# A change to a kernel

A Trainium2 kernel in raw Bass. Each change is traced through the code before it is run; then its result is given, and at the end why.

## The inputs

The reference program's inputs, by name, type and shape:

~~~text
L0_attn_a_X: float32 [8, 512, 128]
L0_attn_a_w_qkv: float32 [128, 3072]
L0_attn_a_w_kvkv: float32 [128, 4096]
L0_attn_a_w_out: float32 [1024, 128]
L0_attn_a_b_out: float32 [128]
L0_attn_b_Wq: float32 [6, 128, 128]
L0_attn_b_bq: float32 [6, 128]
L0_attn_b_Wk: float32 [6, 128, 128]
L0_attn_b_bk: float32 [6, 128]
L0_attn_b_Wv: float32 [6, 128, 128]
L0_attn_b_bv: float32 [6, 128]
L0_attn_b_Wo: float32 [6, 128, 128]
L0_attn_b_bo: float32 [6, 128]
L0_attn_b_omega: float32 [6, 8, 8]
L0_attn_b_g1: float32 [6, 128]
L0_attn_b_be1: float32 [6, 128]
L0_attn_b_W1: float32 [6, 128, 512]
L0_attn_b_bf1: float32 [6, 512]
L0_attn_b_W2: float32 [6, 512, 128]
L0_attn_b_bf2: float32 [6, 128]
L0_attn_b_g2: float32 [6, 128]
L0_attn_b_be2: float32 [6, 128]
L0_ffn_gate_w: float32 [16, 128]
L0_ffn_expert_bias: float32 [16]
L0_ffn_w_gate: float32 [16, 128, 128]
L0_ffn_w_up: float32 [16, 128, 128]
L0_ffn_w_down: float32 [16, 128, 128]
L0_ffn_shared_gate_w: float32 [128, 128]
L0_ffn_shared_up_w: float32 [128, 128]
L0_ffn_shared_down_w: float32 [128, 128]
~~~

## The kernel

This version passes the check below. Parts that the changes do not touch are left out, as marked.

~~~python
from contextlib import ExitStack
import concourse.bass as bass
import concourse.mybir as mybir
import numpy as np
F32 = mybir.dt.float32
BF16 = mybir.dt.bfloat16
F32R = mybir.dt.float32r
ALU = mybir.AluOpType
ACT = mybir.ActivationFunctionType
AX = mybir.AxisListType
P = 128
TILES = 4
SEQ = TILES * P
LN_EPS = 1e-5
STAGES = ("a", "ffn", "b", "ffn")
def norm_block(nc, mem, groups, attention, tag, loads=None):
    with ExitStack() as ctx:
        def sb(name, shape, dt=F32):
            return ctx.enter_context(nc.sbuf_tensor(tag + name, shape, dt))
        def sem(name):
            return ctx.enter_context(nc.semaphore(tag + name))
# ... lines 22 to 35 left out
        with nc.Block() as block:
# ... lines 37 to 48 left out
            def _(dve):
                def statistics(g):
# ... lines 51 to 53 left out
                    at = slice(g * TILES, (g + 1) * TILES)
# ... lines 55 to 61 left out
                    nc.vector.tensor_scalar(var_eps[:, at], mean_var[:, at, 1], LN_EPS, None,
                                            ALU.add).then_inc(eps_done, 1)
# ... lines 64 to 82 left out
            def _(pool):
                if attention:
                    pool.wait_ge(consts, 1)
                for g in range(groups):
                    at = slice(g * TILES, (g + 1) * TILES)
# ... lines 88 to 90 left out
                    if attention:
# ... lines 92 to 96 left out
                        nc.gpsimd.tensor_tensor(x4, x4, mem["b_out4"][:], ALU.add).then_inc(biased, 1)
            if attention:
# ... lines 99 to 109 left out
                def _(act):
                    for g in range(groups):
                        act.wait_ge(turned, g + 1)
                        nc.scalar.copy(mem["xT"][:, g * SEQ:(g + 1) * SEQ], ps_t[g % 2][:]).then_inc(xT_done, 1)
def fills(plan, steps, bank):
    return sum(plan.FILLS[step].split().count(bank) for step in steps)
class Slot:
    def __init__(self, plan, steps, passed, slots, group, layer, parity, new_weights=False, build=None, final=False):
# ... lines 118 to 124 left out
        self.shift = 0 if steps is plan.LEAD else 1
# ... lines 126 to 129 left out
    def fill(self, bank, step):
        plan = self.plan
        n = sum(fills(plan, p, bank) for p in self.passed) + fills(plan, self.steps[:self.steps.index(step)], bank)
        return self.slots * fills(plan, plan.SLOT, bank) + n
def pipeline(e, plan, weights_in, weights_out, body, order=None):
    def run(slot, sequence):
        for step in slot.steps if order is None else [step for step in order if plan.joins(step, slot.steps)]:
            if step != "weights":
# ... lines 138 to 140 left out
    B, once = plan.B, [plan.LEAD, plan.FIRST]
    weights_in(0, None)
    run(Slot(plan, plan.LEAD, [], 0, 0, 0, 0, new_weights=True), {"in": 0, "next": 1})
    run(Slot(plan, plan.FIRST, once[:1], 0, 0, 0, 0), {"in": 1, "next": 2})
    def layer(l, final):
        g = l * B
        def slot(z, parity, **more):
            return Slot(plan, plan.SLOT, once, g + (z - 1), g + z, l, parity, **more)
        weights_out(l, slot(1, 1, final=final))
# ... lines 150 to 152 left out
        if final:
            run(Slot(plan, plan.TAIL, once, g + (B - 2), g + (B - 1), l, 1), {"out": B - 2})
            run(Slot(plan, plan.END, once + [plan.TAIL], g + (B - 2), g + B, l, 0), {"out": B - 1})
        else:
            run(slot(B - 1, 1, new_weights=True), {"in": 0, "next": 1, "out": B - 2})
            run(slot(B, 0), {"in": 1, "next": 2, "out": B - 1})
    for l in range(plan.LAYERS):
        layer(l, l == plan.LAYERS - 1)
# ... lines 161 to 171 stand in the diff
    BANKS = ["a0", "a1", "a2", "s0", "s1", "t0", "t1", "z"]
    WITH = dict(rot="Ys", scale="inc")
    END = "T3 W3 inv outs".split()
    FIRST = [step for step in SLOT if step not in ("T3", "W3", "inv", "outs")]
    TAIL = [step for step in SLOT if step[0] in "STWio" and step not in ("St", "inc")]
    def joins(self, step, steps):
        return self.WITH.get(step, step) in steps
def attention_block(nc, mem, ins, B):
    H, HD, EPS = 16, 64, 1e-8
    PAIRS = H // 2
    U = 2 * TILES
    D_MAJOR = dict(q=0, k=1, kk=2, vk=4)
# ... lines 184 to 186 left out
    with ExitStack() as ctx:
        def sb(name, shape, dt=F32):
            return ctx.enter_context(nc.sbuf_tensor("a_" + name, shape, dt))
        def sem(name):
            return ctx.enter_context(nc.semaphore("a_" + name))
        staged = sb("staged", [P, 6 * P])
        w_hi, w_lo = sb("w_hi", [P, 5 * P], F32R), sb("w_lo", [P, 5 * P], F32R)
        w_o = sb("w_o", [P, P])
        x_hi, x_lo = sb("x_hi", [P, SEQ], F32R), sb("x_lo", [P, SEQ], F32R)
        qv = sb("qv", [P, TILES, 2, P])
        kkT = sb("kkT", [P, SEQ])
        k_own, k_swap = sb("k_own", [P, SEQ]), sb("k_swap", [P, SEQ])
# ... lines 199 to 206 stand in the diff
        norm8 = sb("norm8", [P, U])
        tok = [sb(f"tok{i}", [P, TILES, 3 * P]) for i in range(2)]
        keys = [sb(f"keys{i}", [P, SEQ]) for i in range(2)]
        query = [sb(f"query{i}", [P, SEQ]) for i in range(2)]
        scale = [sb(f"scale{i}", [P, U]) for i in range(2)]
        neg_max = sb("neg_max", [P, U])
        shift = sb("shift", [P, U])
        row_sum = sb("row_sum", [P, U])
        inv_sum = sb("inv_sum", [P, U])
        prob = [[sb(f"prob{i}_{h}", [P, SEQ]) for h in range(2)] for i in range(2)]
        probT = [sb(f"probT{i}", [P, 2, SEQ]) for i in range(2)]
        inv_wide = sb("inv_wide", [P, U, HD])
        inv_rows = sb("inv_rows", [P, SEQ])
        headsT = sb("headsT", [P, SEQ])
        ps = {k: ctx.enter_context(nc.psum_tensor("a_" + k, [P, 512], F32)) for k in ("a2", "t0", "t1", "z")}
        ps_a = ctx.enter_context(nc.psum_tensor("a_a", [P, 2, 512], F32))
# ... lines 223 to 233 stand in the diff
        made_in, made_out, w_built, wrapped = sem("made_in"), sem("made_out"), sem("w_built"), sem("wrapped")
        def begin(e, names):
            for n in names.split():
                e.sem_inc(s[n], 1)
        def wait(e, name, slot, n):
            e.wait_ge(s[name], slot.of(PHASE[name]) * EVENTS[name] + (n + 1))
        def wait_filled(e, bank, slot, step):
            e.wait_ge(filled[bank], slot.fill(bank, step) + 2)
        def wait_emptied(e, bank, slot, step):
            e.wait_ge(emptied[bank], slot.fill(bank, step) + 2)
        def wait_free(e, bank, slot, step):
            e.wait_ge(emptied[bank], slot.fill(bank, step) + 1)
        def wait_staged(e, hp, slot, step=None):
            e.wait_ge(w_loaded, (hp + 1) * 16)
            if slot is not None:
                for bank in ("a0", "a1", "a2"):
                    e.wait_ge(filled[bank], slot.fill(bank, step or slot.steps[0]) + 1)
            e.nop(nofuse=True)
        def rows(h):
            return slice(h * HD, (h + 1) * HD)
        with nc.Block() as block:
            @block.sync
            def _(sp):
# ... lines 257 to 271 left out
                def body(step, slot, sequence):
                    if step == "P3":
                        wait_emptied(sp, "a0", slot, "P3")
                        swap(k_swap, k_own, s["k_swapped"])
                    elif step == "Ys":
                        wait_emptied(sp, "a0", slot, "Ys")
# ... lines 278 to 284 left out
            def _(pool):
# ... lines 286 to 293 left out
                def body(step, slot, sequence):
                    if step in ("X", "Xn"):
                        ahead = 2 * (step == "Xn")
                        if ahead:
                            wait_filled(pool, "a1", slot, "P3")
                            pool.nop(nofuse=True)
                        x_ = sequence_of(mem["xT"], sequence["in" if step == "X" else "next"])
                        nc.gpsimd.tensor_copy(x_hi[:], x_).then_inc(s["xcopy"], 1)
                        wait(pool, "xcopy", slot, ahead + 1)
                        pool.nop(nofuse=True)
                        nc.gpsimd.tensor_tensor(x_lo[:], x_, x_hi[:].bitcast(F32), ALU.subtract).then_inc(s["xcopy"], 1)
                    elif step == "W3":
                        wait(pool, "inv", slot, 1)
                        pool.nop(nofuse=True)
                        nc.gpsimd.tensor_copy(inv_wide[:], inv_sum[:].unsqueeze(2).broadcast_to([P, U, HD])
                                              ).then_inc(s["wide"], 1)
                    elif step == "P3":
                        wait(pool, "k_swapped", slot, 32)
                        pool.nop(nofuse=True)
                        nc.gpsimd.tensor_tensor(k_sin[:], k_swap[:], mem["sin_swap"][:], ALU.mult).then_inc(s["k_sind"], 1)
                        wait(pool, "k_sind", slot, 1)
                        wait(pool, "k_cosd", slot, 1)
                        pool.nop(nofuse=True)
                        nc.gpsimd.tensor_tensor(keys[slot.parity_in][:], k_cos[:], k_sin[:], ALU.add).then_inc(s["keys"], 1)
                    elif step == "inc":
                        wait_emptied(pool, "a2", slot, "inc")
                        pool.nop(nofuse=True)
                        nc.gpsimd.tensor_tensor(norm[:], norm2[:], mem["plus_half"][:, 0:U],
                                                ALU.pow).then_inc(s["pows"], 1)
                pipeline(pool, plan, weights_in, weights_out, body)
            @block.tensor
# ... lines 325 to 330 stand in the diff
                    pass
                def body(step, slot, sequence):
                    def free(bank):
                        wait_free(pe, bank, slot, step)
                    def ready(bank, of):
                        wait_emptied(pe, bank, slot, of)
                    def project(bank, operands, n=512):
                        free(bank)
# ... lines 339 to 341 left out
                        t.then_inc(filled[bank], 1)
                    def project_rows(bank, name):
                        at = D_MAJOR[name] * P
                        project(bank, lambda w, x: (w[:, at:at + P], x[:]))
                    def project_tokens(bank, c):
                        project(bank, lambda w, x: (x[:, c * P:(c + 1) * P], w[:, TOKEN_MAJOR]), 3 * P)
                    tokens = tok[slot.parity_in]
                    if step == "P0":
# ... lines 350 to 352 left out
                        wait(pe, "xcopy", slot, 2)
                        free("a0")
                        free("a1")
                        project_rows("a0", "q")
                        project_rows("a1", "vk")
                    elif step == "P1":
                        project_tokens("a2", 0)
                        project_tokens("a0", 1)
                    elif step == "P2":
                        project_tokens("a1", 2)
                        project_tokens("a2", 3)
# ... lines 364 to 384 stand in the diff
                        ready("a1", "P2")
                        ready("a2", "P2")
# ... lines 387 to 413 stand in the diff
                        for c in range(TILES):
                            for r in range(4):
                                at = c * P + 32 * r
                                t = nc.tensor.matmul(ps["a2"][32 * r:32 * (r + 1), 2 * c:2 * c + 2],
                                                     zk_upto[:, at:at + 32], mem["twos_own"][:], start=True, stop=True)
                        t.then_inc(filled["a2"], 1)
                    elif step == "inv":
                        pe.wait_ge(s["wide"], slot.of("out") + 2)
                        free("t0")
# ... lines 423 to 426 left out
                        t.then_inc(filled["t0"], 1)
                    elif step == "outs":
                        pe.wait_ge(emptied["z"], slot.fill("z", "inv") + 1)
                        pe.wait_ge(made_out, slot.layer + 2)
                        free("a2")
                        for c in range(TILES):
                            t = nc.tensor.matmul(ps["a2"][:, c * P:(c + 1) * P], headsT[:, c * P:(c + 1) * P],
                                                 w_o[:], start=True, stop=True)
                        t.then_inc(filled["a2"], 1)
                    elif step[0] == "S":
                        c = int(step[1])
                        if c == 0:
                            pe.wait_ge(s["keys"], slot.of("mix") + 2)
                            pe.wait_ge(s["query"], slot.of("mix") + 2)
                        own = slice(c * P, (c + 1) * P)
                        for h in range(2):
                            free(f"s{h}")
                        for h in range(2):
                            nc.tensor.matmul(ps[f"s{h}"][:, 0:(c + 1) * P], query[slot.parity][rows(h), own],
                                             keys[slot.parity][rows(h), 0:(c + 1) * P], start=True, stop=False)
                        for half in range(2):
                            for h in range(2):
                                t = nc.tensor.matmul(ps[f"s{h}"][:, c * P + half * HD:(c + 1) * P],
                                                     mem["ident16"][rows(h), half, :],
                                                     mem["future16"][rows(h), half, half * HD:P],
                                                     start=False, stop=half == 1)
                                if half:
                                    t.then_inc(filled[f"s{h}"], 1)
                    elif step[0] == "T":
# ... lines 456 to 458 left out
                        for h in range(2):
                            bank, at = banks[h % len(banks)], (h * n if len(banks) == 1 else 0)
                            wait_emptied(pe, f"s{h}", slot, f"S{c}") if c < TILES - 1 else wait_free(pe, f"s{h}", slot, "T3")
# ... lines 462 to 466 left out
                            if len(banks) == 2 or h == 1:
                                t.then_inc(filled[bank], 1)
                    elif step[0] == "W":
# ... lines 470 to 475 left out
                        for j in range(c + 1):
                            for h in range(2):
                                t = nc.tensor.matmul(ps["z"][rows(h), c * P:(c + 1) * P],
# ... lines 479 to 481 left out
                                                     skip_group_check=True)
                        if c == TILES - 1:
                            t.then_inc(filled["z"], 1)
                pipeline(pe, plan, weights_in, weights_out, body)
            @block.scalar
            def _(act):
                for k in plan.BANKS:
                    act.sem_inc(emptied[k], 1)
# ... lines 490 to 492 left out
                def weights_out(hp, slot):
                    wait_staged(act, hp, slot)
                    nc.scalar.copy(w_o[:], staged[:, 5 * P:6 * P]).then_inc(made_out, 1)
                    act.wait_ge(made_out, hp + 2)
                    act.nop(nofuse=True)
                def body(step, slot, sequence):
                    def full(bank):
                        wait_filled(act, bank, slot, step)
                    if step == "P0":
                        for n in range(2):
                            full(f"a{n}")
                            nc.scalar.copy(qv[:, :, n, :], ps[f"a{n}"].rearrange("p (c n) -> p c n", c=TILES)
                                           ).then_inc(emptied[f"a{n}"], 1)
                    elif step in ("P1", "P2"):
                        if step == "P1":
                            act.wait_ge(filled["z"], slot.fill("z", "P2") + 1)
                            act.nop(nofuse=True)
                        for n, bank in enumerate(plan.FILLS[step].split()):
                            full(bank)
                            nc.scalar.copy(tok[slot.parity_in][:, 2 * (step == "P2") + n, :],
                                           ps[bank][:, 0:3 * P]).then_inc(emptied[bank], 1)
                    elif step == "P3":
                        for dst, bank in ((k_own, "a0"), (kkT, "a1")):
                            full(bank)
                            nc.scalar.copy(dst[:], ps[bank]).then_inc(emptied[bank], 1)
# ... lines 518 to 525 stand in the diff
                    elif step[0] == "T":
                        c = int(step[1])
                        n, banks = (c + 1) * P, plan.FILLS[step].split()
                        for i, bank in enumerate(banks):
                            hs = slice(0, 2) if len(banks) == 1 else slice(i, i + 1)
                            full(bank)
                            nc.scalar.copy(probT[c % 2][:, hs, 0:n],
                                           ps[bank][:, 0:2 * n // len(banks)].rearrange("p (h n) -> p h n", n=n)
                                           ).then_inc(emptied[bank], 1)
                    elif step[0] == "S":
                        c = int(step[1])
                        wait(act, "shifts", slot, c + 1)
                        if c == 0:
                            act.wait_ge(s["inv"], slot.of("mix") + 1)
                            act.nop(nofuse=True)
                        for h in range(2):
                            k = 2 * c + h
                            nc.scalar.activation(prob[c % 2][h][:, 0:(c + 1) * P], ps[f"s{h}"][:, 0:(c + 1) * P],
                                                 ACT.Exp, bias=shift[:, k:k + 1], scale=scale[slot.parity][:, k:k + 1],
                                                 accum_out=row_sum[:, k:k + 1]).then_inc(emptied[f"s{h}"], 1)
                pipeline(act, plan, weights_in, weights_out, body, plan.ACT)
            @block.vector
# ... lines 548 to 554 stand in the diff
                    nc.vector.tensor_copy(w_hi[:], staged[:, 0:5 * P]).then_inc(w_built, 1)
                    dve.wait_ge(w_built, hp + 1)
                    nc.vector.tensor_tensor(w_lo[:], staged[:, 0:5 * P], w_hi[:].bitcast(F32),
                                            ALU.subtract).then_inc(made_in, 1)
                def weights_out(hp, slot):
                    pass
                def body(step, slot, sequence):
                    def full(bank):
                        wait_filled(dve, bank, slot, step)
# ... lines 564 to 591 stand in the diff
                                                     ALU.add).then_inc(s["zk_sums"], 1)
                    elif step == "inc":
                        full("a2")
                        nc.vector.tensor_scalar(norm2[:], ps["a2"][:, 0:U], float(HD * HD), 0.0,
                                                ALU.add, ALU.max).then_inc(emptied["a2"], 1)
                    elif step == "rot":
                        wait_emptied(dve, "a0", slot, "Ys")
                        nc.vector.tensor_tensor(y_cos[:], y_own[:], mem["cos2"][:], ALU.mult).then_inc(s["y_parts"], 1)
                        wait(dve, "y_swapped", slot, 32)
                        nc.vector.tensor_tensor(y_sin[:], y_swap[:], mem["sin_swap"][:], ALU.mult).then_inc(s["y_parts"], 1)
                        wait(dve, "y_parts", slot, 2)
                        nc.vector.tensor_tensor(query[slot.parity_in][:], y_cos[:], y_sin[:], ALU.add).then_inc(s["query"], 1)
                    elif step == "scale":
                        wait(dve, "pows", slot, 1)
                        nc.vector.tensor_scalar(norm8[:], norm[:], EPS, float(HD) ** 0.5,
                                                ALU.add, ALU.mult).then_inc(s["n8"], 1)
                        wait(dve, "n8", slot, 1)
                        nc.vector.reciprocal(scale[slot.parity_in][:], norm8[:]).then_inc(s["scales"], 1)
                        wait(dve, "scales", slot, 1)
                        dve.nop(nofuse=True)
                    elif step[0] == "S":
# ... lines 613 to 616 left out
                        nc.vector.tensor_reduce(neg_max[:, two], ps_s[:, :, 0:(c + 1) * P], AX.X, ALU.max,
                                                negate=True).then_inc(s["negs"], 1)
                        wait(dve, "negs", slot, c + 1)
                        nc.vector.tensor_tensor(shift[:, two], neg_max[:, two], scale[slot.parity][:, two],
                                                ALU.mult).then_inc(s["shifts"], 1)
                    elif step == "W3":
                        for h in range(2):
                            wait_free(dve, f"s{h}", slot, "T3")
                        nc.vector.reciprocal(inv_sum[:], row_sum[:]).then_inc(s["inv"], 1)
                    elif step == "inv":
                        wait_emptied(dve, "t0", slot, "inv")
                        dve.wait_ge(filled["z"], slot.fill("z", "inv") + 1)
                        nc.vector.tensor_tensor(headsT[:], ps["z"][:], inv_rows[:], ALU.mult).then_inc(emptied["z"], 1)
                    elif step == "outs":
                        full("a2")
                        x4 = sequence_of(mem["x"], sequence["out"])
                        nc.vector.tensor_tensor(x4, ps["a2"][:], x4, ALU.add).then_inc(emptied["a2"], 1)
                pipeline(dve, plan, weights_in, weights_out, body, plan.DVE)
class TransformerPlan:
    SLOT = ("turn att project values Wo mapq A1 mapk h1 keys weights F1 sums S0 F2 nums A0 S1").split()
    LEAD = "turn project values mapq mapk keys sums S0 A0 S1".split()
# ... lines 638 to 640 left out
    DVE = "values Wo Wo_norm mapk keys weights F1 sums S0 F2 nums F2_norm S1".split()
    WITH = dict(Wo_norm="Wo", F2_norm="F2")
    FILLS = dict(weights="", turn="w0", project="w1 w0", values="n1", mapq="s0 s1", mapk="s2 s3", keys="w0 w1", sums="w0",
                 S0="s0 s1 s2 s3", S1="s0 s1 s2 s3", A0="n0", A1="n1",
                 nums="w0 n1", att="n0", Wo="n0", h1="n0", F1="s0 s1 s2 s3", F2="w1")
    def joins(self, step, steps):
        return self.WITH.get(step, step) in steps
    BANKS = ["w0", "w1", "s0", "s1", "s2", "s3", "n0", "n1"]
def transformer_block(nc, mem, ins, B):
    L, H, D, FEAT, FT = 6, 16, 8, 16, 4
    V = D + 1
    EPS = 1e-6 * FEAT
    PAIR = 2 * V
    SPAN, SPANS = P // 2, 2 * TILES
# ... lines 655 to 658 left out
    with ExitStack() as ctx:
        def sb(name, shape, dt=F32):
            return ctx.enter_context(nc.sbuf_tensor("t_" + name, shape, dt))
        def sem(name):
            return ctx.enter_context(nc.semaphore("t_" + name))
# ... lines 664 to 672 left out
        rows = sb("rows", [P, 6, P])
# ... lines 674 to 692 left out
        inv = sb("inv", [P, 2, TILES, 8])
# ... lines 694 to 702 left out
        ps = {k: ctx.enter_context(nc.psum_tensor("t_" + k, [P, 512], F32)) for k in plan.BANKS}
        filled = {k: sem("filled_" + k) for k in plan.BANKS}
        emptied = {k: sem("emptied_" + k) for k in plan.BANKS}
# ... lines 706 to 715 left out
        with nc.Block() as block:
            @block.sync
            def _(sp):
# ... lines 719 to 726 left out
                sp.wait_ge(w_loaded, L * 16 * LOADS)
            def begin(e, names):
                for n in names.split():
                    e.sem_inc(s[n], B + 1 if n == "o_new" else 1)
            def wait_staged(e, l, slot, step=None):
                e.wait_ge(w_loaded, (l + 1) * (16 * LOADS))
                if slot is not None:
                    for bank in ("w0", "w1", "s2", "s3"):
                        e.wait_ge(filled[bank], slot.fill(bank, step or slot.steps[0]) + 1)
                e.nop(nofuse=True)
            def wait(e, name, slot, n):
                e.wait_ge(s[name], slot.of(PHASE[name]) * EVENTS[name] + (n + 1 + (B if name == "o_new" else 0)))
            def wait_filled(e, bank, slot, step, n=0):
                e.wait_ge(filled[bank], slot.fill(bank, step) + (n + 2))
            def wait_emptied(e, bank, slot, step, n=0):
                e.wait_ge(emptied[bank], slot.fill(bank, step) + (n + 2))
            def wait_free(e, bank, slot, step, n=0):
                e.wait_ge(emptied[bank], slot.fill(bank, step) + (n + 1))
# ... lines 745 to 747 left out
            def _(pool):
# ... lines 749 to 751 left out
                def weights_out(l, slot):
# ... lines 753 to 756 left out
                    nc.gpsimd.tensor_tensor(be1_bf2[:], next_rows[:, 3 * P:4 * P], next_rows[:, 4 * P:5 * P],
                                            ALU.add).then_inc(made_out["pool"], 1)
# ... lines 759 to 762 left out
                def body(step, slot, sequence):
                    if step == "Wo":
                        tokens = sequence_of(mem["o"], sequence["out"]).rearrange("p (c d) -> p c d", c=TILES)
                        nc.gpsimd.tensor_tensor(o_bias[:], tokens, row(0), ALU.add).then_inc(s["o_bias"], 1)
                    if step in ("Wo", "F2"):
                        k = ("Wo", "F2").index(step)
                        wait(pool, "eps", slot, k + 1)
                        nc.gpsimd.tensor_tensor(m["rstd"][:], m["var_eps"][:],
                                                mem["minus_half"][:, 0:TILES], ALU.pow).then_inc(s["rstd"], 1)
                        wait(pool, "xn", slot, TILES * (k + 1))
# ... lines 773 to 778 left out
                        wait(pool, "scaled", slot, k + 1)
                        pool.nop(nofuse=True)
                        nc.gpsimd.tensor_tensor(out, scaled[:], b, ALU.add).then_inc(s[name], 1)
# ... lines 782 to 784 left out
            def _(pe):
                for k in plan.BANKS:
                    pe.sem_inc(filled[k], 1)
# ... lines 788 to 793 left out
                def scores(slot, t, parity):
# ... lines 795 to 797 left out
                    for u in range(SPANS):
                        for r in range(4):
# ... lines 800 to 802 left out
                            if u == SPANS - 1:
                                mm.then_inc(filled[f"s{r}"], 1)
                def attend(slot, t, parity):
                    bank = f"n{t}"
                    if t == 0:
                        wait(pe, "v_pad", slot, 1)
                        wait(pe, "kv", slot, 2)
# ... lines 810 to 813 left out
                    for u in range(SPANS):
                        at = slice(u * SPAN, (u + 1) * SPAN)
# ... lines 816 to 820 left out
                        for r in range(4):
                            mm = nc.tensor.matmul(ps[bank][strip(r), at],
                                                  v_pad[:, u, 4 * t + r, :, :].rearrange("p h n -> p (h n)"),
                                                  mixed[t][r][:, u, :], start=u == 0, stop=u == SPANS - 1,
                                                  skip_group_check=True)
                    mm.then_inc(filled[bank], 1)
                def body(step, slot, sequence):
                    def free(bank, n=0):
                        wait_free(pe, bank, slot, step, n)
                    def ready(bank, of, n=0):
                        wait_emptied(pe, bank, slot, of, n)
                    if step == "turn":
                        wait(pe, "o_now", slot, 1)
# ... lines 834 to 836 left out
                        t.then_inc(filled["w0"], 1)
                    elif step == "project":
# ... lines 839 to 843 left out
                        for bank, n in (("w1", 0), ("w0", 1)):
                            free(bank)
                            nc.tensor.matmul(ps[bank][:], w_in[:, n, :], oT[:], start=True,
                                             stop=True).then_inc(filled[bank], 1)
                    elif step == "values":
# ... lines 849 to 852 left out
                        t.then_inc(filled["n1"], 1)
                    elif step in ("mapq", "mapk"):
                        j = ("mapq", "mapk").index(step)
                        ready(("w1", "w0")[j], "project")
                        for t_, bank in enumerate((("s0", "s1"), ("s2", "s3"))[j]):
                            free(bank)
                            nc.tensor.matmul(ps[bank][:], omega[:, chunk(t_)], proj[j][t_][:], start=True,
                                             stop=True).then_inc(filled[bank], 1)
                    elif step == "keys":
                        for t_, bank in enumerate(("w0", "w1")):
# ... lines 863 to 867 left out
                            t.then_inc(filled[bank], 1)
                    elif step == "sums":
                        wait(pe, "v_tok", slot, 1)
# ... lines 871 to 873 left out
                        for t_ in range(2):
                            for c in range(TILES):
                                n = 2 if c < TILES - 1 else 1
                                at = (t_ * (SPANS - 1) + 2 * c) * PAIR
# ... lines 878 to 883 left out
                        t.then_inc(filled["w0"], 1)
                    elif step == "S0":
                        wait(pe, "kz", slot, 2)
# ... lines 887 to 889 left out
                    elif step == "S1":
                        wait(pe, "kz", slot, 4)
# ... lines 892 to 896 left out
                    elif step == "nums":
                        for t_ in range(2):
                            wait_free(pe, f"n{t_}", slot, "nums")
                        for t_, bank in enumerate(("w0", "n1")):
# ... lines 901 to 903 left out
                            t.then_inc(filled[bank], 1)
                    elif step == "att":
# ... lines 906 to 910 left out
                        t.then_inc(filled["n0"], 1)
                    elif step == "Wo":
# ... lines 913 to 920 left out
                        t.then_inc(filled["n0"], 1)
# ... lines 922 to 944 left out
            def _(act):
# ... lines 946 to 967 left out
                def body(step, slot, sequence):
# ... lines 969 to 977 left out
                    elif step == "project":
                        for j, bank in enumerate(("w1", "w0")):
                            full(bank)
                            for t_ in range(2):
                                half = slice(64 * t_, 64 * t_ + 64)
# ... lines 983 to 1000 left out
                    elif step == "h1":
                        full("n0")
                        nc.scalar.activation(h1T[:], ps["n0"][:], ACT.Identity, bias=cols[:, 1:2],
                                             scale=cols[:, 0:1]).then_inc(emptied["n0"], 1)
# ... lines 1005 to 1014 left out
            def _(dve):
# ... lines 1016 to 1058 left out
                def body(step, slot, sequence):
# ... lines 1060 to 1084 left out
                    elif step == "sums":
# ... lines 1086 to 1088 left out
                        for c in range(1, TILES):
                            wait(dve, "k_sums", slot, c)
                            at = slice(2 * c, min(2 * c + 2, SPANS - 1))
# ... lines 1092 to 1175 left out
def moe_block(nc, mem, groups, tag):
# ... lines 1177 to 1179 left out
    with ExitStack() as ctx:
        def sb(name, shape, dt=F32):
            return ctx.enter_context(nc.sbuf_tensor(tag + name, shape, dt))
        def bank(name):
            return ctx.enter_context(nc.psum_tensor(tag + name, [P, 512], F32))
        def sem(name):
            return ctx.enter_context(nc.semaphore(tag + name))
# ... lines 1187 to 1223 left out
        with nc.Block() as block:
# ... lines 1225 to 1282 left out
            def _(act):
                for w, (hi, lo), at in STEPS:
                    nc.scalar.copy(hi[:, at], w[:, at]).then_inc(w_hi_done, 1)
                def copy_turned(g, parity):
                    act.wait_ge(turned, g + 1)
                    nc.scalar.copy(xT[:], ps_t[:]).then_inc(xT_done, 1)
                    nc.scalar.copy(x_hi[parity][:], ps_t[:]).then_inc(x_hi_done, 1)
# ... lines 1290 to 1315 left out
            def _(dve):
# ... lines 1317 to 1324 left out
                def normalise(g, piece):
# ... lines 1326 to 1328 left out
                    elif piece == 1:
# ... lines 1330 to 1334 left out
                        nc.vector.tensor_scalar(var_eps[:], mean_var[:, :, 1], LN_EPS, None,
                                                ALU.add).then_inc(eps_done, 1)
# ... lines 1337 to 1346 left out
                def choose(g, parity, piece):
                    done = g * ROUTE + 1
                    if piece == 0:
                        dve.wait_ge(score_done, g + 1)
                        nc.vector.tensor_tensor(select[:], score[:],
                                                mem["expert_bias"][:].unsqueeze(1).broadcast_to([P, TILES, E]),
                                                ALU.add).then_inc(route_step, 1)
# ... lines 1354 to 1364 left out
                    elif piece == 3:
# ... lines 1366 to 1370 left out
                        nc.vector.reduce_sum(total[:], picked[:], AX.X).then_inc(route_step, 1)
# ... lines 1372 to 1384 left out
                def work(g, parity):
# ... lines 1386 to 1420 left out
                    nc.vector.tensor_tensor(x_tile(g, 0, TILES), x_tile(g, 0, TILES),
                                            acc[:].rearrange("p c d -> p (c d)"), ALU.add).then_inc(group_done, 1)
# ... lines 1423 to 1426 left out
        mem = {}
# ... lines 1428 to 1480 left out
def lay_out(t):
# ... lines 1482 to 1489 left out
    HHD = t[f + "w_out"].shape[0]
    HD, pairs = 64, HHD // P
# ... lines 1492 to 1498 left out
    L = t[f + "Wq"].shape[0]
    a["t_sq"] = np.concatenate([t[f + n] for n in ("Wq", "Wk", "Wv", "Wo")], axis=2)
    a["t_w1"] = t[f + "W1"]
    a["t_w2"] = t[f + "W2"].reshape(L, -1, P, P).transpose(0, 2, 1, 3).reshape(L, P, -1)
    heads, _, at = feature_places()
    omega = np.zeros((L, P // 2, 2 * P), np.float32)
    for col in range(2 * P):
        row = heads[col] % 8 * 8
        omega[:, row:row + 8, col] = t[f + "omega"][:, :, at[col]]
    a["t_omega"] = omega
    columns = [t[f + n][:, :, None] for n in ("bq", "bk", "g1", "be1")]
    a["t_cols"] = np.concatenate(columns + [t[f + "bf1"].reshape(L, -1, P).transpose(0, 2, 1)], axis=2)
    a["t_rows"] = np.concatenate([t[f + n] for n in ("bv", "bo", "g1", "be1", "bf2", "g2", "be2")], axis=1)
    return a
def feature_places():
    col = np.arange(2 * P)
    half, strip, head, sign, m = col // P, col // 32 % 4, col // 16 % 2, 1 - 2 * (col // 8 % 2), col % 8
    return 8 * half + 2 * strip + head, sign, m
def tables(HD):
    f32 = np.float32
    i, j = np.arange(P)[:, None], np.arange(P)[None, :]
    freq = (f32(1.0) / f32(10000.0) ** (np.arange(0, HD, 2, dtype=f32) / f32(HD))).astype(f32)
    angle = np.repeat(np.arange(SEQ, dtype=f32)[:, None] * freq[None, :], 2, axis=1).T
    cos, sin = np.cos(angle).astype(f32), np.sin(angle).astype(f32)
    eye = np.eye(HD, dtype=f32) * f32(HD ** 0.5)
    sin_swap = sin.copy()
    sin_swap[0::2] *= -1
    ident, future = np.eye(P, dtype=f32), np.where(j > i, f32(-1e30), f32(0.0))
    bf16 = mybir.dt.np(BF16)
    key, query = i % (P // 2), j[:, :P // 2]
    heads, _, _ = feature_places()
    root = 8 ** -0.25
    squares = (np.arange(P)[:, None] - P // 2) // 8 == heads[None, :] % 8
    return {
        "upto": (key <= query).astype(f32),
        "half_norm": (squares * f32(-0.5 * root * root)).astype(f32),
        "own_head": (heads[:P, None] == np.arange(8 * 9)[None, :] // 9).astype(f32),
# ... lines 1536 to 1542 stand in the diff
    }
def kernel(**inputs):
    import concourse.bacc as bacc
    from concourse.bass_utils import run_bass_kernel_spmd
    t = {k: np.asarray(v) for k, v in inputs.items()}
    arrays = {k: np.ascontiguousarray(v) for k, v in lay_out(t).items()}
    nc = bacc.Bacc("TRN2", target_bir_lowering=False, num_devices=1)
    ins = {k: nc.dram_tensor("in_" + k, list(v.shape), mybir.dt.from_np(v.dtype), kind="ExternalInput").ap()
# ... lines 1551 to 1555 left out
~~~

## The check

Each version is built for the chip and then run in the instruction-level simulator with its race detector on. The run must end, and the outputs must be finite and agree with the reference within bounds. A version can fail by a data race, a semaphore race, a deadlock, NaN or inf, wrong values, a read of memory that it has not written, or a refusal by the build. The simulator fills memory that was never written with NaN and refuses most reads of bytes that still belong to an earlier tile.

## Change 1, to the kernel above

~~~diff
--- before.py
+++ after.py
@@ -161,11 +161,11 @@
 def sequence_of(tokens, z):
     return tokens[:, z * SEQ:(z + 1) * SEQ] if isinstance(z, int) else tokens[:, bass.ds(z * SEQ, SEQ)]
 class AttentionPlan:
-    SLOT = ("P0 T3 S0 P1 W3 inv P2 S1 L0 outs T0 P3 weights T1 St L1 Xn S2 W0 W1 Yi Ys T2 S3 W2 inc").split()
-    LEAD = "X P0 P1 P2 L0 P3 L1 Xn St Yi Ys inc".split()
+    SLOT = ("P0 T3 S0 P1 W3 inv P2 S1 L outs T0 P3 weights T1 St Xn S2 W0 Yi W1 Ys T2 S3 W2 inc").split()
+    LEAD = "X P0 P1 P2 L P3 Xn St Yi Ys inc".split()
     ACT = "P0 T3 S0 P1 inv P2 S1 T0 P3 T1 S2 Ys T2 S3".split()
-    DVE = "W3 S0 inv S1 L0 outs P3 weights St L1 S2 Ys S3 inc rot scale".split()
-    FILLS = dict(X="", Xn="", Yi="", P0="a0 a1", P1="a2 a0", P2="a1 a2", L0="a0 a1", P3="a0 a1", St="a2", L1="a0 a1",
+    DVE = "W3 S0 inv S1 L outs P3 weights St S2 Ys S3 inc rot scale".split()
+    FILLS = dict(X="", Xn="", Yi="", P0="a0 a1", P1="a2 a0", P2="a1 a2", L="a0 a1", P3="a0 a1", St="a2",
                  Ys="a0 a1", inc="a2", inv="t0", outs="a2", T0="t0", weights="", T1="t1", T2="t0 t1", T3="t0 t1",
                  **{f"S{c}": "s0 s1" for c in range(TILES)},
                  **{f"W{c}": "z" if c == TILES - 1 else "" for c in range(TILES)})
@@ -199,8 +199,8 @@
         k_cos, k_sin = sb("k_cos", [P, SEQ]), sb("k_sin", [P, SEQ])
         y_own, y_swap = sb("y_own", [P, SEQ]), sb("y_swap", [P, SEQ])
         y_cos, y_sin = sb("y_cos", [P, SEQ]), sb("y_sin", [P, SEQ])
-        state = sb("state", [P, TILES, HD])
-        lin = [sb(f"lin{h}", [P, TILES, 2, P]) for h in range(2)]
+        state = sb("state", [P, TILES, 2, HD])
+        lin = [sb(f"lin{h}", [P, TILES, 2, HD]) for h in range(2)]
         zk, zk_upto = sb("zk", [P, SEQ]), sb("zk_upto", [P, SEQ])
         norm2 = sb("norm2", [P, U])
         norm = sb("norm", [P, U])
@@ -223,11 +223,13 @@
         ps_s = ctx.enter_context(nc.psum_tensor("a_s", [P, 2, 512], F32))
         for n in range(2):
             ps[f"a{n}"], ps[f"s{n}"] = ps_a[:, n, :], ps_s[:, n, :]
-        yz = ps_a[:].rearrange("p b (c a n) -> p (b c) a n", c=2, a=2)
+        yz = ps_a[:].rearrange("p s (c a n) -> p s c a n", c=TILES, a=2)
+        def by_half(tokens):
+            return tokens[:].rearrange("p (c s n) -> p s c n", c=TILES, s=2)
         filled = {k: sem("filled_" + k) for k in plan.BANKS}
         emptied = {k: sem("emptied_" + k) for k in plan.BANKS}
         EVENTS = dict(xcopy=2, k_swapped=32, k_cosd=1, k_sind=1, keys=1, y_swapped=32, y_parts=2, query=1, zk=1, zk_sums=1,
-                      statec=2, pows=1, n8=1, scales=1, negs=4, shifts=4, inv=1, wide=1)
+                      statec=3, pows=1, n8=1, y_intra=1, scales=1, negs=4, shifts=4, inv=1, wide=1)
         PHASE = {n: "mix" if n in ("negs", "shifts") else "out" if n in ("inv", "wide") else "in" for n in EVENTS}
         s = {n: sem(n) for n in EVENTS}
         w_loaded, state_set = sem("w_loaded"), sem("state_set")
@@ -325,6 +327,7 @@
             def _(pe):
                 for k in plan.BANKS:
                     pe.sem_inc(filled[k], 1)
+                begin(pe, "y_intra")
                 def weights_in(hp, slot):
                     pass
                 def weights_out(hp, slot):
@@ -364,21 +367,20 @@
                     elif step == "P3":
                         project_rows("a0", "k")
                         project_rows("a1", "kk")
-                    elif step in ("L0", "L1"):
-                        half = int(step[1])
-                        if half == 0:
-                            ready("a0", "P0")
-                            ready("a1", "P0")
+                    elif step == "L":
                         for h in range(2):
-                            free(f"a{h}")
-                        for c in (2 * half, 2 * half + 1):
-                            for h in range(2):
-                                t = nc.tensor.matmul(ps[f"a{h}"][:, (c % 2) * 2 * P:(c % 2 + 1) * 2 * P],
-                                                     qv[rows(h), c, 1, :],
-                                                     qv[rows(h), c, :, :].rearrange("p a n -> p (a n)"),
-                                                     start=True, stop=True)
-                                if c % 2:
-                                    t.then_inc(filled[f"a{h}"], 1)
+                            ready(f"a{h}", "P0")
+                        for bank in ("a0", "a1"):
+                            free(bank)
+                        for c in range(TILES):
+                            for half in range(2):
+                                for h in range(2):
+                                    t = nc.tensor.matmul(ps[f"a{h}"][rows(half), c * P:(c + 1) * P]
+                                                         .rearrange("p (a n) -> p a n", a=2),
+                                                         qv[rows(h), c, 1, rows(half)], qv[rows(h), c, :, rows(half)],
+                                                         start=True, stop=True)
+                                    if c == TILES - 1 and half == 1:
+                                        t.then_inc(filled[f"a{h}"], 1)
                     elif step == "St":
                         ready("a2", "P1")
                         ready("a0", "P1")
@@ -387,27 +389,38 @@
                         free("a2")
                         for c in range(TILES - 1):
                             for h in range(2):
-                                t = nc.tensor.matmul(ps["a2"][rows(h), c * HD:(c + 1) * HD],
-                                                     tokens[:, c, 2 * P + h * HD:2 * P + (h + 1) * HD],
-                                                     tokens[:, c, h * HD:(h + 1) * HD], start=True, stop=True)
+                                nc.tensor.matmul(ps["a2"][rows(h), c * HD:(c + 1) * HD],
+                                                 tokens[:, c, 2 * P + h * HD:2 * P + (h + 1) * HD],
+                                                 tokens[:, c, h * HD:(h + 1) * HD], start=True, stop=True)
+                        for c in range(TILES):
+                            at = (TILES - 1 + c) * HD
+                            for h in range(2):
+                                t = nc.tensor.matmul(ps["a2"][rows(h), at:at + HD],
+                                                     tokens[rows(0), c, 2 * P + h * HD:2 * P + (h + 1) * HD],
+                                                     tokens[rows(0), c, h * HD:(h + 1) * HD], start=True, stop=True)
                         t.then_inc(filled["a2"], 1)
                     elif step == "Yi":
-                        for half in ("L0", "L1"):
-                            for h in range(2):
-                                ready(f"a{h}", half)
-                        for c in range(TILES):
-                            for h in range(2):
-                                nc.tensor.matmul(yz[rows(h), c, :, :], tokens[:, c, h * HD:(h + 1) * HD],
-                                                 lin[h][:, c, :, :], start=c % 2 == 0, stop=False, skip_group_check=True)
+                        for half in range(2):
+                            ready(f"a{half}", "P3")
+                        for c in range(TILES):
+                            for half in range(2):
+                                for h in range(2):
+                                    t = nc.tensor.matmul(yz[rows(h), half, c, :, :],
+                                                         tokens[rows(half), c, h * HD:(h + 1) * HD],
+                                                         lin[h][rows(half), c, :, :], start=c == 0, stop=False,
+                                                         skip_group_check=True)
+                        t.then_inc(s["y_intra"], 1)
                     elif step == "Ys":
                         ready("a2", "St")
+                        wait(pe, "y_intra", slot, 1)
                         pe.nop(nofuse=True)
-                        for c in range(TILES):
-                            for h in range(2):
-                                t = nc.tensor.matmul(yz[rows(h), c, :, :], state[rows(h), c, :], qv[rows(h), c, :, :],
-                                                     start=False, stop=c % 2 == 1, skip_group_check=True)
-                            if c % 2:
-                                t.then_inc(filled[f"a{c // 2}"], 1)
+                        for half in range(2):
+                            for c in range(TILES):
+                                for h in range(2):
+                                    t = nc.tensor.matmul(yz[rows(h), half, c, :, :], state[rows(h), c, half, :],
+                                                         qv[rows(h), c, :, rows(half)], start=False, stop=c == TILES - 1,
+                                                         skip_group_check=True)
+                            t.then_inc(filled[f"a{half}"], 1)
                     elif step == "inc":
                         wait(pe, "zk_sums", slot, 1)
                         free("a2")
@@ -518,8 +531,7 @@
                     elif step == "Ys":
                         full("a0")
                         full("a1")
-                        nc.scalar.copy(y_own[:].rearrange("p (c n) -> p c n", c=TILES), yz[:, :, 0, :]
-                                       ).then_inc(emptied["a0"], 1)
+                        nc.scalar.copy(by_half(y_own), yz[:, :, :, 0, :]).then_inc(emptied["a0"], 1)
                     elif step == "inv":
                         full("t0")
                         nc.scalar.copy(inv_rows[:], ps["t0"][:]).then_inc(emptied["t0"], 1)
@@ -548,7 +560,7 @@
             def _(dve):
                 dve.sem_inc(made_in, 1)
                 begin(dve, "k_cosd y_parts query zk zk_sums statec n8 scales negs shifts inv")
-                nc.vector.tensor_copy(state[:, 0, :], mem["state0"][:]).then_inc(state_set, 1)
+                nc.vector.tensor_copy(state[:, 0, 0, :], mem["state0"][:]).then_inc(state_set, 1)
                 dve.wait_ge(state_set, 1)
                 def weights_in(hp, slot):
                     wait_staged(dve, hp, slot, "weights")
@@ -564,28 +576,31 @@
                     if step == "P3":
                         wait_emptied(dve, "a0", slot, "P3")
                         nc.vector.tensor_tensor(k_cos[:], k_own[:], mem["cos2"][:], ALU.mult).then_inc(s["k_cosd"], 1)
-                    elif step in ("L0", "L1"):
-                        half = int(step[1])
+                    elif step == "L":
                         for h in range(2):
                             full(f"a{h}")
                             nc.vector.tensor_tensor(
-                                lin[h][:, 2 * half:2 * half + 2, :, :].rearrange("p c a n -> p c (a n)"),
-                                ps[f"a{h}"].rearrange("p (c n) -> p c n", c=2),
-                                mem["lin_mask"][:].unsqueeze(1).broadcast_to([P, 2, 2 * P]),
+                                lin[h][:].rearrange("p c a n -> p c (a n)"),
+                                ps[f"a{h}"].rearrange("p (c n) -> p c n", c=TILES),
+                                mem["lin_mask"][:].unsqueeze(1).broadcast_to([P, TILES, P]),
                                 ALU.mult).then_inc(emptied[f"a{h}"], 1)
                     elif step == "St":
                         full("a2")
                         for c in range(TILES - 1):
                             if c:
                                 wait(dve, "statec", slot, c)
-                            t = nc.vector.tensor_tensor(state[:, c + 1, :], ps["a2"][:, c * HD:(c + 1) * HD],
-                                                        mem["state0"][:] if c == 0 else state[:, c, :], ALU.add)
-                            t.then_inc(s["statec"] if c < TILES - 2 else emptied["a2"], 1)
+                            nc.vector.tensor_tensor(state[:, c + 1, 0, :], ps["a2"][:, c * HD:(c + 1) * HD],
+                                                    mem["state0"][:] if c == 0 else state[:, c, 0, :],
+                                                    ALU.add).then_inc(s["statec"], 1)
+                        wait(dve, "statec", slot, TILES - 1)
+                        nc.vector.tensor_tensor(state[:, :, 1, :],
+                                                ps["a2"][:, (TILES - 1) * HD:(2 * TILES - 1) * HD]
+                                                .rearrange("p (c n) -> p c n", c=TILES),
+                                                state[:, :, 0, :], ALU.add).then_inc(emptied["a2"], 1)
                     elif step == "Ys":
                         wait_emptied(dve, "a1", slot, "P3")
                         wait_emptied(dve, "a0", slot, "Ys")
-                        nc.vector.tensor_tensor(zk[:].rearrange("p (c n) -> p c n", c=TILES), yz[:, :, 1, :],
-                                                kkT[:].rearrange("p (c n) -> p c n", c=TILES),
+                        nc.vector.tensor_tensor(by_half(zk), yz[:, :, :, 1, :], by_half(kkT),
                                                 ALU.mult).then_inc(emptied["a1"], 1)
                         wait_emptied(dve, "a1", slot, "Ys")
                         nc.vector.tensor_tensor_scan(zk_upto[:], mem["ones"][:], zk[:], 0.0, ALU.mult,
@@ -1536,7 +1551,7 @@
         "strip_head": np.stack([(np.arange(P) // 16 % 2 == p) for p in range(2)], axis=1).astype(f32),
         "twos_own": 2.0 * (i // HD == np.arange(2)[None, :]).astype(f32), "ones": np.ones((P, SEQ), f32),
         "state0": np.concatenate([eye, eye], axis=0),
-        "lin_mask": np.concatenate([(i <= j), (i < j) + 0.5 * (i == j)], axis=1).astype(f32),
+        "lin_mask": np.concatenate([(key <= query), (key < query) + 0.5 * (key == query)], axis=1).astype(f32),
         "cos2": np.concatenate([cos, cos]), "sin_swap": np.concatenate([sin_swap, sin_swap]),
         "ident16": np.tile(ident.reshape(2, HD, P).transpose(1, 0, 2), (2, 1, 1)).astype(bf16),
         "future16": np.tile(future.reshape(2, HD, P).transpose(1, 0, 2), (2, 1, 1)).astype(bf16),
~~~

### Trace

1. The diff, hunk by hunk.
   - Plan: `L0`/`L1` become one `L` before `outs`. `Yi` moves before `W1`. Fills of a0/a1 drop by one per slot.
   - Buffers: `state` becomes [P,4,2,64], and each `lin` becomes [P,4,2,64].
   - Views and events: `yz` becomes [p, s, c, a, n] with s as the bank, and `by_half` is new. `statec=3`, and a new `y_intra=1`.
   - PE: `begin(pe, "y_intra")`. `L` writes a0/a1. `St` writes 448 columns of a2. `Yi` and `Ys` are rewritten by halves.
   - ACT: `Ys` copies through `by_half`.
   - DVE: the state init, one `L`, an extra `St` add, and `zk` through `by_half`.
   - Tables: `lin_mask` shrinks to [128,128].

2. Fill counts. In LEAD, a0 is filled by P0, P1, L, P3, Ys, and a1 by P0, P2, L, P3, Ys. `emptied` starts at 1. For P3 in LEAD, fill(a0) = 3, so `free` needs 4: the initial one plus ACT P0, ACT P1 and DVE L. `ready("a0", "P3")` needs 5, which is ACT's `k_own` copy. Ys brings it to 6, and FIRST's P0 asks 5+1 = 6. `FIRST` keeps the new `L`. `TAIL` selects by "STWio", so it excludes `L`. The counts agree with the PE filling each bank once per listed step.

3. Deadlock. PE runs S1, L, outs, T0, P3, T1, St, S2, W0, Yi, W1, Ys. DVE runs S1, L, outs, P3, weights, St, S2, Ys. ACT runs S1, T0, P3, T1, S2, Ys. PE's P3 needs DVE's L, which needs only PE's L. Yi needs ACT's P3, which follows T0. Ys needs DVE's St, which needs PE's earlier St. ACT's Ys follows S2 on both sides. Each wait points to earlier work.

4. `L` operands. For c=0, half=1, h=0: stationary `qv[0:64, 0, 1, 64:128]` is 64×64, moving `qv[0:64, 0, :, 64:128]` is [64,2,64], and the output is a0 partitions 64–127, columns 0–127. At c=3 the columns are 384–511, inside the bank. Bank a_h is fed only from row tile h, so two row tiles never meet in a bank here. `start=True` on every matmul clears bits, but no later L matmul accumulates. The increments at c=3, half=1 are the last writes to each bank.

5. Does Yi read `lin` before DVE writes it, now that it waits on P3 rather than on the linear step? PE's P3 ran `free(bank)` on both a0 and a1, which demands DVE's L increments, and PE runs Yi after P3. `lin[0]` and `lin[1]` are both covered. The next slot's overwrite waits on that slot's filled L, behind the old Yi in PE order, and the Trainium skill's TensorE page says matmuls start and complete in program order.

6. Mask and values. L's DVE input is [P,4,128], and the mask [P,128] is broadcast to [P,4,128]. Columns are (a,n), with 64 for a=0 using key<=query and 64 for a=1 using key<query plus half the diagonal. `key = i % 64` matches partition half*64+key. Both names are defined above the returned dictionary. Lines 1428 to 1480, where `mem` is built, are left out.

7. `St`. Chunk sums take columns 0–191, and first-half sums take (3+c)*64, so 192–447 of 512. All four token chunks are awaited by `ready` on a2/a0 at P1 and a1/a2 at P2. The second loop contracts `tokens[rows(0), ...]`, K=64, after the K=128 matmuls, into the same bank. Can two row tiles clash? All the K=64 ones share one row tile, whose rows are also rows of the 128-row tile, so these are not disjoint row tiles running side by side, and the column ranges are disjoint as well.

8. `statec`. `begin` gives 1. At slot 0 the waits are 2 before c=1, 3 before c=2, then 4 after three increments; slot 1 uses 3+2, 3+3, 3+4. The final add reads `state[:, :, 0, :]` for c=0..3: c=0 from `state_set`, the others after statec reached 4. It has one PSUM input and one SBUF input. a2 is emptied once, by the last reader. `Ys` waits on that increment, so both state halves exist.

9. `Yi` bits. The first trip is c=0, half=0, h=0: the start clears bank 0, partitions 0–63, and sets columns 0–127. h=1 does partitions 64–127, and half=1 repeats in bank 1. At c=1 the bits at columns 128–255 are clear, so it overwrites; c=3 covers 384–511. Every bank × quadrant therefore has one clear, before anything to be kept. Bank `half` is fed only by row tile `half`.

10. Ys uses row tile h into bank `half`. For h=0, half=1 that is row tile 0 onto bank 1, partitions 0–63, where Yi used row tile 64. The PSUM page warns that different row tiles of one tiling mode in one bank × quadrant collide. The line answering this is `wait(pe, "y_intra", slot, 1)`. At slot 0 it needs 2: 1 from `begin` plus 1 from Yi's last matmul. At slot 1 it needs 3. The increment sits on an engine matmul, and matmuls complete in order, so all of Yi has landed. Inside Ys, h=0 and h=1 share a bank but use different quadrants.

11. Ys values. `state[rows(h), c, half, :]` is the sum before the half, and `qv[rows(h), c, :, rows(half)]` supplies its queries. State plus the intra-half part covers every key exactly once, including the a=1 half diagonal.

12. Readers of `yz`. ACT waits for both banks, then reads [P,2,4,64]. DVE waits for `emptied["a0"]` at Ys before reading, so ACT and DVE do not share a bank at once. DVE still reads a0 after a0 is released: can the next P0 write it? PE calls `free("a0")` and `free("a1")` before either projection, and a1 is released only by DVE's read.

13. Are the four-dimension views legal? `by_half(zk)` steps 64, 128 and 1, so three free dimensions beside the partitions. The Trainium skill's DVE operand page gives the tensor-tensor layout three 3-D patterns, and the SBUF page counts partitions apart from the step pairs. Token c*128+s*64+n lands in order, so the scan sees tokens in sequence.

14. Space: `state` grows by 1 KiB per partition and the two `lin` shrink by 2 KiB each, so SBUF use falls. One semaphore is added.

15. Weights and `Xn` still follow P3, the last projection; `k_own`, `kkT` and `qv` are next overwritten behind later PE fills. Removing L1 drops no ordering that P3's `free` and the a1 release do not supply.

16. No fault was found. The riskiest new access is Ys accumulating from another row tile into Yi's banks, closed by the `y_intra` wait. The remaining doubt is the mixed K=128 and K=64 writes in a2 and the unprinted load of the smaller mask. The forecast is a pass.

Verdict before the run: it passes the check (chance of passing: 84 in 100).

### Result

The version passed the check. It also gave the right result on a Trainium2 chip.

## Why change 1 passed

A near version failed with a data race:

~~~text
PsumBankConflict: PSUM bank conflict (core 0): PE WRITE(a_a) and the earlier PE WRITE(a_a) both use PSUM bank 4, partitions 64-95, and nothing orders them: the earlier instruction is PE instruction #100 and engine PE is only synchronized with PE instructions through #86. PSUM collision: two Tensor Engine matmuls from different row tiles (stationary operands at SBUF partitions 0 and 64, tiling mode 64x64) write the same PSUM bank quadrant (partitions 64-127 and 64-127) without ordering. The PE array runs different row tiles of one tiling mode concurrently; on trn2 this is NRT error 1004 (PSUM_COLLISION) at 4 or more fp32 columns per matmul and silently wrong sums at 1-2 columns.
[cut]
~~~

From that version to this one:

~~~diff
--- before.py
+++ after.py
@@ -230,5 +230,5 @@
         emptied = {k: sem("emptied_" + k) for k in plan.BANKS}
         EVENTS = dict(xcopy=2, k_swapped=32, k_cosd=1, k_sind=1, keys=1, y_swapped=32, y_parts=2, query=1, zk=1, zk_sums=1,
-                      statec=3, pows=1, n8=1, scales=1, negs=4, shifts=4, inv=1, wide=1)
+                      statec=3, pows=1, n8=1, y_intra=1, scales=1, negs=4, shifts=4, inv=1, wide=1)
         PHASE = {n: "mix" if n in ("negs", "shifts") else "out" if n in ("inv", "wide") else "in" for n in EVENTS}
         s = {n: sem(n) for n in EVENTS}
@@ -328,4 +328,5 @@
                 for k in plan.BANKS:
                     pe.sem_inc(filled[k], 1)
+                begin(pe, "y_intra")
                 def weights_in(hp, slot):
                     pass
@@ -405,10 +406,12 @@
                             for half in range(2):
                                 for h in range(2):
-                                    nc.tensor.matmul(yz[rows(h), half, c, :, :],
-                                                     tokens[rows(half), c, h * HD:(h + 1) * HD],
-                                                     lin[h][rows(half), c, :, :], start=c == 0, stop=False,
-                                                     skip_group_check=True)
+                                    t = nc.tensor.matmul(yz[rows(h), half, c, :, :],
+                                                         tokens[rows(half), c, h * HD:(h + 1) * HD],
+                                                         lin[h][rows(half), c, :, :], start=c == 0, stop=False,
+                                                         skip_group_check=True)
+                        t.then_inc(s["y_intra"], 1)
                     elif step == "Ys":
                         ready("a2", "St")
+                        wait(pe, "y_intra", slot, 1)
                         pe.nop(nofuse=True)
                         for half in range(2):
~~~

The likeliest place to break is `Ys` accumulating into the banks that `Yi` has just written. `Yi` contracts `tokens[rows(half), ...]`, so bank `half` is fed from row tile `half`. `Ys` contracts `state[rows(h), c, half, :]`, so the same bank is fed from row tile `h`. In bank 0, `h=1` changes row tile 0 to 64 on partitions 64–127; in bank 1, `h=0` changes 64 to 0 on partitions 0–63.

The near version lacked `y_intra`, and its run stopped on two PE writes of `a_a`, bank 4, from SBUF partitions 0 and 64, both on partitions 64–127. That fits only `Yi` with `half=0, h=1` against `Ys` with `half=0, h=1`: on partitions 64–127 bank 1 keeps row tile 64 in both steps.

The rule, in the PSUM page and the message, is that different row tiles of one tiling mode may not write one bank quadrant unordered.

The passing version puts `t.then_inc(s["y_intra"], 1)` on the last of 16 `Yi` matmuls, and `wait(pe, "y_intra", slot, 1)` before `Ys`. `begin(pe, "y_intra")` gives 1, so slot 0 waits for 2 and slot 1 for 3. The TensorE page has matmuls complete in program order, so that one increment covers all 16. Inside `Yi` different row tiles use different banks, and inside `Ys` different quadrants.

The trace in hindsight. The forecast was right. Step 10 decided it: it named the row tile change in Yi's banks, the 2 and 3 that the wait needs, and the matmul that carries the increment. The near version's message shows the same hazard on partitions 64–127, where step 10's example was bank 1, partitions 0–63.



The result settles the doubts in step 16: the K=128 and K=64 writes into a2 ran without a collision, on the chip with the right result, and the smaller mask loaded. Step 6 rested on the left-out lines that build `mem`.

To carry over. When a change splits a contraction into 64-row halves, list the row tile of each matmul by bank and quadrant; where a later step accumulates there from another row tile, look for a wait on an increment carried by the earlier step's last matmul.
